# A change to a kernel

A Trainium2 kernel in raw Bass. Each change is traced through the code before it is run; then its result is given, and at the end why.

## The inputs

From the reference program:

~~~python
kernel_name = 'mk_decoder_preln_d2_seqx_r8_9673e3'
~~~

The reference program's inputs, by name, type and shape:

~~~text
x: float32 [32, 64, 256]
ctx_512: float32 [32, 64, 64]
L0_attn_Wq: float32 [256, 256]
L0_attn_Wk: float32 [256, 256]
L0_attn_Wv: float32 [256, 256]
L0_attn_Wp: float32 [256, 256]
L0_ffn_gate_w: float32 [64, 256]
L0_ffn_gu_w: float32 [64, 128, 256]
L0_ffn_dp_w: float32 [64, 256, 64]
L0_ffn_sh_gate_w: float32 [64, 256]
L0_ffn_sh_up_w: float32 [64, 256]
L0_ffn_sh_down_w: float32 [256, 64]
L0_ffn_sh_gate1_w: float32 [1, 256]
L1_attn_w_project: float32 [768, 256]
L1_attn_w_out: float32 [256, 256]
L1_xattn_Wq: float32 [2048, 256]
L1_xattn_w_kc_q: float32 [16, 128, 192]
L1_xattn_w_kc_kv: float32 [16, 128, 64]
L1_xattn_W_qr: float32 [16, 192, 64]
L1_xattn_W_kr: float32 [16, 64, 64]
L1_xattn_Wo: float32 [256, 2048]
L1_ffn_gate_w: float32 [256, 768]
L1_ffn_up_w: float32 [256, 768]
L1_ffn_down_w: float32 [768, 256]
L1_ffn_gate_scale: float32 [768]
L1_ffn_up_scale: float32 [768]
L1_ffn_down_scale: float32 [256]
~~~

## The kernel

This version passes the check below. Parts that the changes do not touch are left out, as marked.

~~~python
from collections import namedtuple
from contextlib import ExitStack
import concourse.bass as bass
from concourse import mybir
F32 = mybir.dt.float32
BF16 = mybir.dt.bfloat16
F16 = mybir.dt.float16
I32 = mybir.dt.int32
ALU = mybir.AluOpType
ACT = mybir.ActivationFunctionType
AX = mybir.AxisListType
P = 128
SEQ = 64
# ... lines 14 to 20 stand in the diff
KV = 8
CTX = 64
EXPERTS = 64
NE = EXPERTS + 2
PAIRS = NE // 2
WCOLS = 2 * DC * P + D
# ... lines 27 to 33 stand in the diff
DCQ = 192
EPS = 1e-5
ROUND = 1.5 * 2.0 ** 23
F8STEP = 1.5 * 2.0 ** 20
F8MIN = 2.0 ** -6
# ... lines 39 to 50 stand in the diff
l_q_ps l_q l_rope l_s_ps l_sub l_exp l_p l_pt_ps l_pt l_cT_ps l_cT l_o_ps
y_done out_stored
""".split()
Signals = namedtuple("Signals", SIGNALS)
STATS = (("bn", 6), ("mv", 2), ("ve", 1), ("rstd", 1), ("am", 1), ("sc", 1), ("dq", 1), ("c3", 3), ("mx", 48), ("mr", 48),
         ("rr", 48), ("rmax", 16), ("l", 32), ("rl", 32), ("m8", 8), ("nm", 1), ("sg", 1), ("a", 16), ("b", 16), ("c", 16))
Stats = namedtuple("Stats", [name for name, _ in STATS])
class Place:
    sem = last = i = None
# ... lines 60 to 83 stand in the diff
        cst = sb("cst", [P, C_END])
# ... lines 85 to 97 left out
        wsum = sb("wsum", [P, 16])
        wabs = wsum[:, 0:4]
# ... lines 100 to 129 stand in the diff
            at[0] += n
            return r
# ... lines 132 to 134 left out
        wout_s = region(P, DC * D).rearrange("p (c n) -> p c n", c=DC)
        fcols = 2 * DC * FFN + FC * D
# ... lines 137 to 153 stand in the diff
        wkckv_s = xT_hi[:, 0, :].bitcast(F32).rearrange("p (h n) -> p h n", h=HEADS)
        woT_s = sb("woT_pair", [P, 2, 2, D])
        DONE_B = BLOCKS * PAIRS
        block = ctx.enter_context(nc.Block())
        def b3(ap, n):
            return ap.unsqueeze(2).broadcast_to([ap.shape[0], ap.shape[1], n])
        def rep(ap, n):
            return ap.unsqueeze(1).broadcast_to([ap.shape[0], n, ap.shape[1]])
        def g16(ap, n):
            return ap.rearrange("p (h d) -> p h d", d=n)
        @block.sync
        def _(sp):
            for free in (S.h32, S.h_lo, S.s2_done):
                sp.sem_inc(free, 2)
            sp.sem_inc(S.acc_read, 1)
            sp.dma_start(cst[:], consts).then_inc(S.const_loaded, 16)
            sp.dma_start(mraw[:], maskb).then_inc(S.const_loaded, 16)
            sp.dma_start(l0raw, l0w).then_inc(S.l0_loaded, 16)
# ... lines 172 to 181 stand in the diff
            for dst, src in ((wproj_s, wproj), (wout_s, wout), (fsc, ffn_scale), (dsc, down_scale)):
                sp.dma_start(dst, src).then_inc(S.w1_loaded, 16)
            sp.dma_start(woT_s[:, 0], woT[:, 0]).then_inc(S.woT_even, 16)
            sp.dma_start(woT_s[:, 1], woT[:, 1]).then_inc(S.woT_odd, 16)
            for m in range(2, 8):
                sp.wait_ge(S.p_an_ps, m - 1)
                sp.dma_start(woT_s[:, m % 2], woT[:, m]).then_inc((S.woT_even, S.woT_odd)[m % 2], 16)
            sp.wait_ge(S.p_an_ps, 8)
            sp.dma_start(fraw, ffn_w).then_inc(S.f_loaded, 16)
            with sp.Fori(0, BLOCKS) as nb:
                sp.wait_ge(S.y_done, nb + 1)
                sp.dma_start(out[:, bass.ds(nb * TPB, TPB), :], x[:, bass.ds(nb * TPB, TPB), :]).then_inc(S.out_stored, 16)
            sp.wait_ge(S.out_stored, 16 * BLOCKS)
        @block.tensor
        def _(pe):
# ... lines 197 to 202 left out
            pe.wait_ge(S.consts_ready, 1)
            pe.wait_ge(S.prep, 1)
            pe.matmul(psW[0][:, 0:4], ones[:], wsum[:, 0:4], start=True, stop=True).then_inc(S.sums_ps, 1)
            pe.wait_ge(S.tern_ready, 1)
            def probs_T(u, exp_done, n, out_signal):
                pe.wait_ge(exp_done, n)
                transposes(psS[u], chunks(E[u], 8)).then_inc(out_signal, 1)
            with pe.Fori(0, TILES // SLOTS) as i:
                t = [SLOTS * i + u for u in slot]
                n = [SLOTS * i + (u + 1) for u in slot]
                for u in slot:
                    pe.wait_ge(S.a_xn, n[u])
# ... lines 215 to 218 left out
                for u in slot:
                    pe.wait_ge(S.a_xT, n[u])
# ... lines 221 to 246 left out
                for u in slot:
                    pe.wait_ge(S.a_yn, n[u])
                    transposes(psW[u], chunks(qkv[u], 2)).then_inc(S.a_yT_ps, 1)
# ... lines 250 to 254 left out
                for u in slot:
                    pe.wait_ge(S.x_xn, n[u])
                    pe.wait_ge(S.x_kv, n[u])
                    transposes(psW[u], chunks(xn[u], 2) + chunks(E[u], 2)).then_inc(S.x_opT_ps, 1)
# ... lines 259 to 264 stand in the diff
                                last = pe.matmul(psS[u][64 * b:64 * b + 64, 512 * r:512 * r + 512],
# ... lines 266 to 268 left out
                        last.then_inc((S.x_s_ps0, S.x_s_ps1)[c], 1)
                    for u in slot:
                        probs_T(u, (S.x_exp0, S.x_exp1)[c], n[u], (S.x_pt_ps0, S.x_pt_ps1)[c])
                    for u in slot:
                        pe.wait_ge((S.x_pt0, S.x_pt1)[c], n[u])
# ... lines 274 to 280 stand in the diff
                        last.then_inc((S.x_y_ps0, S.x_y_ps1)[c], 1)
                for u in slot:
                    pe.wait_ge(S.m_xn, n[u])
                    transposes(psW[u], chunks(xn[u], 2)).then_inc(S.m_xT_ps, 1)
                for u in slot:
                    pe.wait_ge(S.m_xT, n[u])
                    for c in range(DC):
# ... lines 288 to 305 stand in the diff
                pe.wait_ge(S.rwx_ready, g + 1)
# ... lines 307 to 310 left out
                last.then_inc(S.gu_ps, 1)
# ... lines 312 to 324 stand in the diff
                expert_in(nb, 0, 0)
# ... lines 326 to 330 left out
                expert_in(nb, PAIRS - 1, 0)
# ... lines 332 to 337 stand in the diff
                if m:
# ... lines 339 to 470 left out
        def _(act):
            def copy(o, i, **kw):
                return act.activation(o, i, ACT.Copy, **kw)
            act.wait_ge(S.const_loaded, 32)
            def pt_copy(u, ps_done, n, out_signal):
                act.wait_ge(ps_done, n)
                copy(PT[u].rearrange("p m q -> p (m q)"), psS[u]).then_inc(out_signal, 1)
            def values_bd(u, src, dst):
                for b in range(2):
                    for j in range(2):
                        last = copy(dst[64 * j:64 * j + 64, b, :, j, :], src[64 * b:64 * b + 64, :, j, :])
                return last
            act.wait_ge(S.pool_init, 1)
# ... lines 484 to 505 stand in the diff
                    act.wait_ge(S.a_yT_ps, n[u])
                    copy(opT[u][:, 0:2].rearrange("p c q -> p (c q)"), psW[u][:, 0:256]).then_inc(S.a_yT, 1)
                for u in slot:
# ... lines 509 to 513 left out
                    for b in range(2):
                        for j in range(2):
                            last = copy(vbx[u][64 * j:64 * j + 64, b, :, j, :], c3[64 * b:64 * b + 64])
# ... lines 517 to 527 stand in the diff
                    act.wait_ge(S.m_xT_ps, n[u])
                    copy(opT[u][:, 0:2].rearrange("p c q -> p (c q)"), psW[u][:, 0:256]).then_inc(S.m_xT, 1)
# ... lines 530 to 534 left out
                for u in slot:
# ... lines 536 to 542 stand in the diff
                act.activation(b_sg[s], PS[:, 3 * s, :], ACT.Silu, scale=1.0 / WSCALE).then_inc(S.sg, 1)
# ... lines 544 to 550 stand in the diff
                expert_unit(nb, PAIRS - 1, 0)
            for m in range(8):
                act.wait_ge(S.p_g_ps, m + 1)
                copy(E[0][0:96, 0:256], PS[0:96, 0, 0:256]).then_inc(S.p_g, 1)
                act.wait_ge(S.p_t_ps, m + 1)
                copy(E[0][:, 256:384], PS[:, 1, 0:128]).then_inc(S.p_t, 1)
# ... lines 557 to 562 stand in the diff
                nl = [SLOTS * i + (u + 1) for u in slot]
                for u in slot:
                    act.wait_ge(S.a_xT_ps, n[u])
                    copy(opT[u][:, 0:2].rearrange("p c q -> p (c q)"), psW[u][:, 0:256]).then_inc(S.a_xT, 1)
                for u in slot:
                    act.wait_ge(S.a_qkv_ps, n[u])
                    copy(qkv[u][:, 0:D], psW[u][:, 0:D], scale=HD ** -0.5)
                    copy(qkv[u][:, D:3 * D], psW[u][:, D:3 * D]).then_inc(S.a_qkv, 1)
                for u in slot:
                    act.wait_ge(S.a_qkv, n[u])
# ... lines 573 to 582 stand in the diff
                    act.wait_ge(S.a_yT_ps, n[u])
                    copy(opT[u][:, 0:2].rearrange("p c q -> p (c q)"), psW[u][:, 0:256]).then_inc(S.a_yT, 1)
                for u in slot:
# ... lines 586 to 592 stand in the diff
                    last.then_inc(S.x_vbd, 1)
                    act.wait_ge(S.x_opT, n[u])
# ... lines 595 to 598 left out
                    act.wait_ge(S.l_q_ps, nl[u])
# ... lines 600 to 606 stand in the diff
                    act.wait_ge(S.l_cT_ps, nl[u])
                    copy(kq[u], psS[u]).then_inc(S.l_cT, 1)
                for u in slot:
                    act.wait_ge(S.m_xT_ps, n[u])
                    copy(opT[u][:, 0:2].rearrange("p c q -> p (c q)"), psW[u][:, 0:256]).then_inc(S.m_xT, 1)
# ... lines 612 to 616 left out
            with act.Fori(0, BLOCKS) as nb:
                for m in range(FC):
                    s = m % 2
                    act.wait_ge(S.gu_ps, nb * FC + (DONE_B + m + 1))
                    act.activation(b_sg[s], PS[:, 3 * s, :], ACT.Silu, scale=fsc[:, m:m + 1]).then_inc(S.sg, 1)
                    act.wait_ge(S.h32, nb * FC + (DONE_B + m + 3))
                    act.wait_ge(S.s2_done, nb * FC + (DONE_B + m + 1))
                    copy(b_hi[s], b_h[s]).then_inc(S.h_hi, 1)
        @block.gpsimd
        def _(pool):
            pool.memset(nhalf[:], -0.5)
# ... lines 628 to 638 stand in the diff
            pool.tensor_copy(mbias[:], mraw[:])
            pool.tensor_copy(ident_h[:], ident).then_inc(S.consts_ready, 1)
            pool.wait_ge(S.consts_ready, 1)
            def rsqrt(u, var, n, rstd):
                pool.wait_ge(var, n)
                pool.tensor_tensor(T[u].rstd, T[u].ve, nhalf[:], ALU.pow).then_inc(rstd, 1)
# ... lines 645 to 675 left out
            with pool.Fori(0, BLOCKS) as nb:
# ... lines 677 to 679 left out
                with pool.Fori(0, (PAIRS - 3) // 2) as j:
                    for s in range(2):
                        pool.wait_ge(S.gu_ps, nb * PAIRS + 2 * j + (s + 1))
                        spread_routing(nb, 2 * j + (s + 2), s)
                        expert_lo(nb, 2 * j + s, s)
                pool.wait_ge(S.gu_ps, nb * PAIRS + (PAIRS - 2))
                spread_routing(nb, PAIRS - 1, 0)
                expert_lo(nb, PAIRS - 3, 0)
                expert_lo(nb, PAIRS - 2, 1)
# ... lines 689 to 696 stand in the diff
                nl = [SLOTS * i + (u + 1) for u in slot]
                for u in slot:
                    rsqrt(u, S.a_var, n[u], S.a_rstd)
                for u in slot:
                    pool.wait_ge(S.a_qkT, n[u])
# ... lines 702 to 721 left out
        def _(dve):
            at = Place()
            def step(ins):
                ins.then_inc(at.sem, 1)
                at.done += 1
            def mine():
                if at.done:
                    dve.wait_ge(at.sem, (SLOTS * at.steps) * at.i + (at.steps * at.u + at.done))
                else:
                    dve.wait_ge(at.last[0], (SLOTS * at.last[1]) * at.i + at.last[1] * (at.u + 1))
# ... lines 732 to 763 left out
            def xt(t):
                return x[:, bass.ds(t, 1), :].rearrange("p a d -> p (a d)")
            def norm(t, var, rstd, xn_done=None, after=None):
                def moments(u, n, mine):
                    if after is not None:
                        dve.wait_ge(after, n)
                        dve.sem_inc(S.dve_passed, 1)
                    step(dve.bn_stats(T[u].bn, xt(t[u])))
                    mine()
                    dve.sem_inc(S.dve_passed, 1)
                    step(dve.bn_aggr(T[u].mv, T[u].bn))
                    mine()
# ... lines 776 to 782 stand in the diff
                        ins.then_inc(xn_done, 1)
                return (moments, 2), (apply, 1 if xn_done is None else 0)
            def less_max(scores, sub_done):
                def stage(u, n, mine):
# ... lines 787 to 793 stand in the diff
                    dve.wait_ge(S.m_hi, n)
                    for c in range(DC):
                        last = dve.tensor_tensor(xT_lo[:, c, bass.ds(t[u] * P, P)], opT[u][:, c], xT_hi[:, c, bass.ds(t[u] * P, P)], ALU.subtract)
                    if done is None:
                        step(last)
                    else:
                        last.then_inc(done, 1)
                return stage, 0 if done else 1
            with dve.Fori(0, TILES // SLOTS) as i:
                t = [SLOTS * i + u for u in slot]
# ... lines 804 to 810 stand in the diff
                    step(dve.reciprocal(T[u].sc, T[u].am))
# ... lines 812 to 820 stand in the diff
                    ps = g16(psW[u][:, 0:3 * D], HD)
                    Eq = E[u][:, 0:3 * D]
# ... lines 823 to 835 left out
                    step(dve.tensor_tensor(g16(Eq, HD), ps, b3(T[u].rr, HD), ALU.mult))
# ... lines 837 to 860 stand in the diff
                    mine()
# ... lines 862 to 878 left out
                def quantize_o(u, n, mine):
# ... lines 880 to 895 left out
                    dve.tensor_tensor(xt(t[u]), xt(t[u]), E[u][:, 0:D], ALU.add).then_inc(S.a_done, 1)
# ... lines 897 to 912 stand in the diff
                    dve.wait_ge(S.m_lg_ps, n)
# ... lines 914 to 923 left out
                def weigh(u, n, mine):
# ... lines 925 to 939 left out
                    mine()
# ... lines 941 to 953 stand in the diff
                dve.scalar_tensor_tensor(b_a[s], PS[:, 3 * s + 1, :], 1.0 / WSCALE, b_sg[s], ALU.mult, ALU.mult).then_inc(S.prod, 1)
# ... lines 955 to 967 stand in the diff
            dve.tensor_scalar(fexp, fexp, F8MIN, F8STEP, ALU.max, ALU.mult).then_inc(S.prep, 1)
            dve.wait_ge(S.prep, 14)
            dve.tensor_tensor(fraw, fraw, fexp, ALU.add).then_inc(S.prep, 1)
            dve.wait_ge(S.prep, 15)
            dve.tensor_tensor(fraw, fraw, fexp, ALU.subtract).then_inc(S.prep, 1)
# ... lines 973 to 975 left out
            dve.tensor_tensor(fw16, fraw, fexp, ALU.add).then_inc(S.f_ready, 1)
            with dve.Fori(0, TILES // SLOTS) as i:
                t = [SLOTS * i + u for u in slot]
                n = [SLOTS * i + (u + 1 + TILES) for u in slot]
# ... lines 980 to 986 stand in the diff
                    mine()
                    dve.wait_ge(S.a_y_ps, n)
                    dve.tensor_tensor(g16(qkv[u][:, 0:D], HD), g16(psW[u][:, 0:D], HD), b3(T[u].rl[:, 0:16], HD), ALU.mult).then_inc(S.a_yn, 1)
                def attn_o(u, n, mine):
                    dve.wait_ge(S.a_o_ps, n)
# ... lines 992 to 1002 stand in the diff
                stages(stage_steps["c"], i, n,
# ... lines 1004 to 1006 left out
            with dve.Fori(0, BLOCKS) as nb:
                for m in range(FC):
                    s = m % 2
                    dve.wait_ge(S.sg, nb * FC + (DONE_B + m + 1))
# ... lines 1011 to 1019 stand in the diff
        return np.ascontiguousarray(w.reshape(-1, 128, w.shape[1]).transpose(1, 0, 2))
# ... lines 1021 to 1037 left out
    maskb[:, SEQ:] = np.tile(np.eye(SEQ), (1, 2))
# ... lines 1039 to 1044 left out
    ew = np.zeros((P, PAIRS, WCOLS), f)
    ew[:, :, :2 * D] = gu.reshape(PAIRS, 2, 2, 64, DC, P).transpose(5, 0, 2, 4, 1, 3).reshape(P, PAIRS, 2 * D)
    ew[:, :, 2 * D:] = dp.reshape(PAIRS, 2, D, 64).transpose(1, 3, 0, 2).reshape(P, PAIRS, D)
    return dict(
        x_in=np.ascontiguousarray(a["x"].reshape(TILES, P, D).transpose(1, 0, 2)),
        ctx_in=np.ascontiguousarray(a["ctx_512"].reshape(TILES, P, CTX).transpose(1, 0, 2)),
# ... lines 1051 to 1057 stand in the diff
        wkcqT=np.ascontiguousarray(a["L1_xattn_w_kc_q"].reshape(HEADS, P, 2, 96).transpose(3, 0, 2, 1)),
# ... lines 1059 to 1078 left out
~~~

## The check

Each version is built for the chip and then run in the instruction-level simulator with its race detector on. The run must end, and the outputs must be finite and agree with the reference within bounds. A version can fail by a data race, a semaphore race, a deadlock, NaN or inf, wrong values, a read of memory that it has not written, or a refusal by the build. The simulator fills memory that was never written with NaN and refuses most reads of bytes that still belong to an earlier tile.

## Change 1, to the kernel above

~~~diff
--- before.py
+++ after.py
@@ -14,7 +14,7 @@
 D = 256
 DC = D // P
 TILES = 16
-SLOTS = 2
+SLOTS = 4
 HEADS = 16
 HD = D // HEADS
 XHD = 8
@@ -27,7 +27,6 @@
 BLOCK = 512
 BLOCKS = TILES * P // BLOCK
 TPB = BLOCK // P
-CHUNK = PAIRS * WCOLS // TILES
 WSCALE = 64.0
 FFN = 768
 FC = FFN // P
@@ -39,12 +38,12 @@
 F8OVER = 3.4028234e38 / 460.0
 C_ID, C_M16, C_M8, C_COS, C_SIN, C_DQ, C_END = 0, 128, 136, 144, 208, 272, 320
 SIGNALS = """
-x_loaded ctx_loaded const_loaded l0_loaded wchunk_loaded w_hi w_lo router_loaded woT_even woT_odd
+x_loaded ctx_loaded const_loaded l0_loaded pair_even pair_odd w_hi w_lo router_loaded woT_even woT_odd
 pool_init consts_ready prep sums_ps tern_ready
 a_var a_rstd a_xn a_xT_ps a_xT a_qkv_ps a_qkv a_vbd a_qkT_ps a_qkT a_kbd a_s_ps a_sub a_exp a_w
 a_pt_ps a_pt a_y_ps a_yn a_yT_ps a_yT a_o_ps a_done
 x_var x_rstd x_xn x_kv x_vbd x_opT_ps x_opT x_kbd x_s_ps0 x_sub0 x_exp0 x_pt_ps0 x_pt0 x_y_ps0
-x_s_ps1 x_sub1 x_exp1 x_pt_ps1 x_pt1 x_y_ps1 x_done
+x_s_ps1 x_half x_sub1 x_exp1 x_pt_ps1 x_pt1 x_y_ps1 x_done
 m_var m_rstd m_xn m_xT_ps m_xT m_hi m_lg_ps m_negmax m_exp m_done
 dve_passed pe_passed pool_passed gu_ps rwx_ready sg prod h32 h_hi h_lo s2_done acc_read
 p_loaded p_g_ps p_g p_t_ps p_t p_an_ps p_an f_loaded f_ready w1_loaded kvd_zero
@@ -60,24 +59,24 @@
     steps = done = u = 0
 def build(nc, x_in, ctx_in, consts, maskb, l0w, router, experts, wproj, wout, wqrT, wkrT, wkcqT, wq,
           wkckv, woT, ffn_w, ffn_scale, down_scale, out):
+    nc.disable_value_cache = True
     with ExitStack() as ctx:
         def sb(name, shape, dt=F32):
             return ctx.enter_context(nc.sbuf_tensor(name, shape, dt))
         S = Signals(*(ctx.enter_context(nc.semaphore(name)) for name in SIGNALS))
-        stage_steps = {ph: [ctx.enter_context(nc.semaphore(f"{ph}_steps{k}")) for k in range(c)] for ph, c in (("a", 18), ("c", 8))}
+        stage_steps = {ph: [ctx.enter_context(nc.semaphore(f"{ph}_steps{k}")) for k in range(c)] for ph, c in (("a", 19), ("c", 8))}
         PS = ctx.enter_context(nc.psum_tensor("PS", [P, 8, 512], F32))
-        psS = [PS[:, 4 * u:4 * u + 2, :].rearrange("p a n -> p (a n)") for u in range(SLOTS)]
-        psW = [PS[:, 4 * u + 2:4 * u + 4, :].rearrange("p a n -> p (a n)") for u in range(SLOTS)]
+        psS = psW = [PS[:, 2 * u:2 * u + 2, :].rearrange("p a n -> p (a n)") for u in range(SLOTS)]
         x = sb("x", [P, TILES, D])
         ctxs = sb("ctxs", [P, TILES, CTX])
         wreg = sb("wreg", [P, PAIRS * WCOLS])
-        w_hi = wreg[:, 0:PAIRS * WCOLS // 2].bitcast(F16)
-        w_lo = wreg[:, PAIRS * WCOLS // 2:].bitcast(F16)
+        w_hi = wreg[:].bitcast(F16)
+        w_lo = w_hi[:, WCOLS:]
         xT_hi = sb("xT_hi", [P, DC, TILES * P], F16)
         xT_lo = sb("xT_lo", [P, DC, TILES * P], F16)
         rw_hi = sb("rw_hi", [P, TILES, NE], F16)
         rw_lo = sb("rw_lo", [P, TILES, NE], F16)
-        wstage = sb("wstage", [P, CHUNK])
+        wstage = sb("wstage", [P, 2, WCOLS])
         tern = sb("tern", [P, DC, 3 * D], BF16)
         ternp = sb("ternp", [P, DC, D])
         rout = sb("rout", [P, DC, EXPERTS + 1])
@@ -100,30 +99,42 @@
         wmul = wsum[:, 4:8]
         wdq = wsum[:, 8:11]
         slot = range(SLOTS)
-        xn = [sb(f"xn{u}", [P, D]) for u in slot]
-        qi = [sb(f"qi{u}", [P, D], BF16) for u in slot]
-        qiT = [sb(f"qiT{u}", [P, DC, P], BF16) for u in slot]
-        qkv = [sb(f"qkv{u}", [P, 3 * D]) for u in slot]
-        opT = [sb(f"opT{u}", [P, 4, P]) for u in slot]
-        kbd = [sb(f"kbd{u}", [P, 2, 2, 8, SEQ]) for u in slot]
-        PT = [kbd[u][:, 0].rearrange("p b h s -> p (b h s)").rearrange("p (m q) -> p m q", q=P) for u in slot]
-        kq = [kbd[u][:, 1].rearrange("p b h s -> p (b h s)") for u in slot]
-        E = [sb(f"E{u}", [P, HEADS * SEQ]) for u in slot]
-        vbd = [sb(f"vbd{u}", [P, 2, 8, 2, HD]) for u in slot]
-        vbx = [sb(f"vbx{u}", [P, 2, KV, 2, XHD]) for u in slot]
-        st = [sb(f"st{u}", [P, 352]) for u in slot]
+        end = [PAIRS * WCOLS]
+        def per_slot(name, n):
+            parts = []
+            for u in slot:
+                if u < 2:
+                    parts.append(sb(f"{name}{u}", [P, n])[:])
+                else:
+                    end[0] -= n
+                    parts.append(wreg[:, end[0]:end[0] + n])
+            return parts
+        xn = per_slot("xn", D)
+        qi = [r.bitcast(BF16) for r in per_slot("qi", D // 2)]
+        qiT = [r.bitcast(BF16).rearrange("p (c q) -> p c q", c=DC) for r in per_slot("qiT", DC * P // 2)]
+        qkv = per_slot("qkv", 3 * D)
+        opT = [r.rearrange("p (c q) -> p c q", c=4) for r in per_slot("opT", 4 * P)]
+        kbd_flat = per_slot("kbd", 4 * 8 * SEQ)
+        kbd = [r.rearrange("p (c b h s) -> p c b h s", c=2, b=2, h=8) for r in kbd_flat]
+        PT = [r[:, 0:2 * 8 * SEQ].rearrange("p (m q) -> p m q", q=P) for r in kbd_flat]
+        kq = [r[:, 2 * 8 * SEQ:] for r in kbd_flat]
+        E = per_slot("E", HEADS * SEQ)
+        vbd_flat = per_slot("vbd", 2 * 8 * 2 * HD)
+        vbx_flat = per_slot("vbx", 2 * KV * 2 * XHD)
+        vbd = [r.rearrange("p (b m j d) -> p b m j d", b=2, m=8, j=2) for r in vbd_flat]
+        vbx = [r.rearrange("p (b m j d) -> p b m j d", b=2, m=KV, j=2) for r in vbx_flat]
+        st = per_slot("st", sum(n for _, n in STATS))
         def stat(u):
             ends = [sum(n for _, n in STATS[:k + 1]) for k in range(len(STATS))]
             return Stats(*(st[u][:, end - n:end] for end, (_, n) in zip(ends, STATS)))
         T = [stat(u) for u in slot]
-        kflat = [kbd[u][:].rearrange("p c b h s -> p (c b h s)") for u in slot]
-        b_sg = [kflat[u][:, 0:512] for u in slot]
-        b_a = [kflat[u][:, 512:1024] for u in slot]
-        b_h = [kflat[u][:, 1024:1536] for u in slot]
-        b_hi = [kflat[u][:, 1536:1792].bitcast(F16) for u in slot]
-        b_lo = [kflat[u][:, 1792:2048].bitcast(F16) for u in slot]
-        b_rw = [qkv[u][:, 0:512].bitcast(F16).rearrange("p (k a c) -> p k a c", k=2, a=TPB) for u in slot]
-        l0raw = w_lo[:, 0:4 * DC * D * 2].bitcast(F32).rearrange("p (m c n) -> p m c n", m=4, c=DC)
+        b_sg = [r[:, 0:512] for r in kbd_flat]
+        b_a = [r[:, 512:1024] for r in kbd_flat]
+        b_h = [r[:, 1024:1536] for r in kbd_flat]
+        b_hi = [r[:, 1536:1792].bitcast(F16) for r in kbd_flat]
+        b_lo = [r[:, 1792:2048].bitcast(F16) for r in kbd_flat]
+        b_rw = [r[:, 0:512].bitcast(F16).rearrange("p (k a c) -> p k a c", k=2, a=TPB) for r in qkv]
+        l0raw = wreg[:, 0:4 * DC * D].rearrange("p (m c n) -> p m c n", m=4, c=DC)
         at = [0]
         def region(parts, n):
             r = wreg[0:parts, at[0]:at[0] + n]
@@ -137,17 +148,18 @@
         fw16 = region(P, fcols // 2).bitcast(F16)
         fsc = region(P, 2 * FC)
         dsc = region(P, D)
+        kvd = [region(P, 512).rearrange("p (k b n) -> p k b n", k=2, b=2) for _ in slot]
+        assert at[0] <= end[0], (at[0], end[0])
         mark = at[0]
         wqrT_s = region(64, HEADS * DCQ).rearrange("p (h n) -> p h n", h=HEADS)
         wkrT_s = region(64, HEADS * CTX).rearrange("p (h n) -> p h n", h=HEADS)
         wkcqT_s = region(96, HEADS * 2 * P).rearrange("p (h c n) -> p h c n", h=HEADS, c=2)
         wq_s = region(P, HEADS * D).rearrange("p (h n) -> p h n", h=HEADS)
         assert at[0] <= PAIRS * WCOLS, at[0]
-        kvd = [region(P, 512).rearrange("p (k b n) -> p k b n", k=2, b=2) for _ in slot]
-        assert at[0] <= PAIRS * WCOLS, at[0]
         at[0] = mark
         fraw = region(P, fcols)
         fexp = region(P, fcols)
+        assert at[0] <= PAIRS * WCOLS, at[0]
         fw_g = fw16[:, 0:DC * FFN].rearrange("p (c n) -> p c n", c=DC)
         fw_u = fw16[:, DC * FFN:2 * DC * FFN].rearrange("p (c n) -> p c n", c=DC)
         fw_d = fw16[:, 2 * DC * FFN:].rearrange("p (m n) -> p m n", m=FC)
@@ -172,10 +184,14 @@
             sp.dma_start(x[:], x_in).then_inc(S.x_loaded, 16)
             sp.dma_start(ctxs[:], ctx_in).then_inc(S.ctx_loaded, 16)
             sp.dma_start(rout[:], router).then_inc(S.router_loaded, 16)
-            sp.dma_start(wstage[:], experts[:, 0, :]).then_inc(S.wchunk_loaded, 16)
-            with sp.Fori(0, TILES - 1) as t:
-                sp.wait_ge(S.w_lo, t + 1)
-                sp.dma_start(wstage[:], experts[:, t + 1, :]).then_inc(S.wchunk_loaded, 16)
+            for p in range(2):
+                sp.dma_start(wstage[:, p], experts[:, p, :]).then_inc((S.pair_even, S.pair_odd)[p], 16)
+            with sp.Fori(0, (PAIRS - 3) // 2) as j:
+                for s in range(2):
+                    sp.wait_ge(S.w_lo, 2 * j + (s + 1))
+                    sp.dma_start(wstage[:, s], experts[:, bass.ds(2 * j + (s + 2), 1), :].rearrange("p a n -> p (a n)")).then_inc((S.pair_even, S.pair_odd)[s], 16)
+            sp.wait_ge(S.w_lo, PAIRS - 2)
+            sp.dma_start(wstage[:, 0], experts[:, PAIRS - 1, :]).then_inc(S.pair_even, 16)
             sp.wait_ge(S.s2_done, 2 + BLOCKS * PAIRS)
             for dst, src in ((wqrT_s, wqrT), (wkrT_s, wkrT), (wkcqT_s, wkcqT), (wq_s, wq), (wkckv_s, wkckv)):
                 sp.dma_start(dst, src).then_inc(S.p_loaded, 16)
@@ -259,6 +275,8 @@
                 for c in range(DC):
                     for u in slot:
                         pe.wait_ge(S.x_kbd, n[u])
+                        if c:
+                            pe.wait_ge(S.x_half, n[u])
                         pe.sem_inc(S.pe_passed, 1)
                         for b in range(2):
                             for r in range(2):
@@ -274,7 +292,7 @@
                         pe.wait_ge(S.x_vbd, n[u])
                         for m in range(8):
                             for b in range(2):
-                                last = pe.matmul(psW[u][64 * b:64 * b + 64, P * c + 16 * m:P * c + 16 * m + 16],
+                                last = pe.matmul(psW[u][64 * b:64 * b + 64, 16 * m:16 * m + 16],
                                                  PT[u][:, m, 64 * b:64 * b + 64],
                                                  vbx[u][:, b, 4 * c + m // 2].rearrange("p j d -> p (j d)"),
                                                  start=True, stop=True)
@@ -288,18 +306,19 @@
                         last = pe.matmul(psW[u][:, 512:512 + EXPERTS + 1], opT[u][:, c], rout[:, c], start=(c == 0), stop=(c == DC - 1))
                     last.then_inc(S.m_lg_ps, 1)
             pe.wait_ge(S.m_done, TILES)
-            pe.wait_ge(S.w_lo, TILES)
-            pe.wait_ge(S.w_hi, TILES)
             pe.wait_ge(S.pool_init, 1)
             acc = [PS[:, 6 + k // 2, 256 * (k % 2):256 * (k % 2) + 256] for k in range(TPB)]
             def expert_in(nb, p, s):
                 g = nb * PAIRS + p
+                if isinstance(nb, int):
+                    pe.wait_ge(S.w_hi, p + 1)
+                    pe.wait_ge(S.w_lo, p + 1)
                 pe.wait_ge(S.h32, g + 1)
                 for h in range(2):
                     o = PS[:, 3 * s + h, :]
                     k = 0
                     for c in range(DC):
-                        w = p * WCOLS + (h * DC + c) * P
+                        w = p * (2 * WCOLS) + (h * DC + c) * P
                         for wt, xt in ((w_hi, xT_hi), (w_hi, xT_lo), (w_lo, xT_hi)):
                             pe.matmul(o, wt[:, bass.ds(w, P)], xt[:, c, bass.ds(nb * BLOCK, BLOCK)], start=(k == 0), stop=(k == 5))
                             k += 1
@@ -312,13 +331,13 @@
             def expert_out(nb, p, s):
                 pe.wait_ge(S.h_lo, nb * PAIRS + p + 3)
                 pe.wait_ge(S.h_hi, nb * PAIRS + p + 1)
-                w = p * WCOLS + 2 * DC * P
+                w = p * (2 * WCOLS) + 2 * DC * P
                 for tb in range(TPB):
                     for h, wt in ((b_hi, w_hi), (b_hi, w_lo), (b_lo, w_hi)):
                         last = pe.matmul(acc[tb], h[s][:, tb * P:tb * P + P], wt[:, bass.ds(w, D)],
                                          start=False, stop=False, skip_group_check=True)
                 last.then_inc(S.s2_done, 1)
-            with pe.Fori(0, BLOCKS) as nb:
+            def experts_block(nb):
                 pe.wait_ge(S.acc_read, nb + 1)
                 for k in range(2):
                     pe.matmul(PS[:, 6 + k, :], zeros[:, 0:P], zeros[:], start=True, stop=True, skip_group_check=True)
@@ -332,6 +351,9 @@
                 expert_out(nb, PAIRS - 3, 0)
                 expert_out(nb, PAIRS - 2, 1)
                 expert_out(nb, PAIRS - 1, 0)
+            experts_block(0)
+            with pe.Fori(1, BLOCKS) as nb:
+                experts_block(nb)
             pe.wait_ge(S.acc_read, BLOCKS + 1)
             pe.wait_ge(S.p_loaded, 16 * 5)
             for m in range(8):
@@ -484,22 +506,18 @@
             with act.Fori(0, TILES // SLOTS) as i:
                 t = [SLOTS * i + u for u in slot]
                 n = [SLOTS * i + (u + 1) for u in slot]
-                def split_hi(u):
-                    act.wait_ge(S.wchunk_loaded, SLOTS * 16 * i + 16 * (u + 1))
-                    copy(w_hi[:, bass.ds(t[u] * CHUNK, CHUNK)], wstage[:], scale=WSCALE).then_inc(S.w_hi, 1)
                 for u in slot:
                     act.wait_ge(S.a_xT_ps, n[u])
-                    copy(qiT[u][:].rearrange("p c q -> p (c q)"), psW[u].bitcast(BF16)[:, 0:DC * P]).then_inc(S.a_xT, 1)
+                    copy(qiT[u].rearrange("p c q -> p (c q)"), psW[u].bitcast(BF16)[:, 0:DC * P]).then_inc(S.a_xT, 1)
                 for u in slot:
                     act.wait_ge(S.a_qkv, n[u])
                     v = qkv[u][:, 2 * D:3 * D].rearrange("p (m j d) -> p m j d", j=2, d=HD)
                     values_bd(u, v, vbd[u]).then_inc(S.a_vbd, 1)
                     act.wait_ge(S.a_qkT_ps, n[u])
-                    copy(opT[u][:].rearrange("p c q -> p (c q)"), psW[u][:, 0:512]).then_inc(S.a_qkT, 1)
+                    copy(opT[u].rearrange("p c q -> p (c q)"), psW[u][:, 0:512]).then_inc(S.a_qkT, 1)
                 for u in slot:
                     act.wait_ge(S.a_sub, n[u])
-                    act.activation(E[u][:], E[u][:], ACT.Exp).then_inc(S.a_exp, 1)
-                split_hi(0)
+                    act.activation(E[u], E[u], ACT.Exp).then_inc(S.a_exp, 1)
                 for u in slot:
                     pt_copy(u, S.a_pt_ps, n[u], S.a_pt)
                 for u in slot:
@@ -517,11 +535,11 @@
                     last.then_inc(S.x_vbd, 1)
                 for u in slot:
                     act.wait_ge(S.x_opT_ps, n[u])
-                    copy(opT[u][:].rearrange("p c q -> p (c q)"), psW[u][:, 0:512]).then_inc(S.x_opT, 1)
+                    copy(opT[u].rearrange("p c q -> p (c q)"), psW[u][:, 0:512]).then_inc(S.x_opT, 1)
                 for c in range(DC):
                     for u in slot:
                         act.wait_ge((S.x_sub0, S.x_sub1)[c], n[u])
-                        act.activation(E[u][:], E[u][:], ACT.Exp).then_inc((S.x_exp0, S.x_exp1)[c], 1)
+                        act.activation(E[u], E[u], ACT.Exp).then_inc((S.x_exp0, S.x_exp1)[c], 1)
                     for u in slot:
                         pt_copy(u, (S.x_pt_ps0, S.x_pt_ps1)[c], n[u], (S.x_pt0, S.x_pt1)[c])
                 for u in slot:
@@ -536,7 +554,9 @@
                     act.wait_ge(S.m_negmax, n[u])
                     act.activation(E[u][:, 128:128 + EXPERTS], E[u][:, 0:EXPERTS], ACT.Exp, bias=T[u].nm)
                     act.activation(T[u].sg, E[u][:, EXPERTS:EXPERTS + 1], ACT.Exp, scale=-1.0).then_inc(S.m_exp, 1)
-                split_hi(1)
+            def split_hi(p, s):
+                act.wait_ge((S.pair_even, S.pair_odd)[s], 8 * (p - s) + 16)
+                copy(w_hi[:, bass.ds(p * (2 * WCOLS), WCOLS)], wstage[:, s], scale=WSCALE).then_inc(S.w_hi, 1)
             def expert_unit(nb, p, s):
                 g = nb * PAIRS + p
                 act.wait_ge(S.gu_ps, g + 1)
@@ -544,7 +564,17 @@
                 act.wait_ge(S.h32, g + 3)
                 act.wait_ge(S.s2_done, g + 1)
                 copy(b_hi[s], b_h[s]).then_inc(S.h_hi, 1)
-            with act.Fori(0, BLOCKS) as nb:
+            act.wait_ge(S.m_done, TILES)
+            split_hi(0, 0)
+            split_hi(1, 1)
+            with act.Fori(0, (PAIRS - 3) // 2) as j:
+                for s in range(2):
+                    split_hi(2 * j + (s + 2), s)
+                    expert_unit(0, 2 * j + s, s)
+            split_hi(PAIRS - 1, 0)
+            for p in range(PAIRS - 3, PAIRS):
+                expert_unit(0, p, p % 2)
+            with act.Fori(1, BLOCKS) as nb:
                 with act.Fori(0, (PAIRS - 1) // 2) as j:
                     for s in range(2):
                         expert_unit(nb, 2 * j + s, s)
@@ -557,6 +587,7 @@
                 act.wait_ge(S.p_an_ps, m + 1)
                 copy(A_w[:, :, P * m:P * m + P], PS[:, 2, 0:256].rearrange("p (c n) -> p c n", c=DC))
                 copy(N_w[:, m], PS[:, 3, 0:D]).then_inc(S.p_an, 1)
+            act.wait_ge(S.kvd_zero, 2 * SLOTS - 2)
             with act.Fori(0, TILES // SLOTS) as i:
                 t = [SLOTS * i + u for u in slot]
                 n = [SLOTS * i + (u + 1 + TILES) for u in slot]
@@ -573,10 +604,10 @@
                     v = qkv[u][:, 2 * D:3 * D].rearrange("p (m j d) -> p m j d", j=2, d=HD)
                     values_bd(u, v, vbd[u]).then_inc(S.a_vbd, 1)
                     act.wait_ge(S.a_qkT_ps, n[u])
-                    copy(opT[u][:].rearrange("p c q -> p (c q)"), psW[u][:, 0:512]).then_inc(S.a_qkT, 1)
+                    copy(opT[u].rearrange("p c q -> p (c q)"), psW[u][:, 0:512]).then_inc(S.a_qkT, 1)
                 for u in slot:
                     act.wait_ge(S.a_sub, n[u])
-                    act.activation(E[u][:], E[u][:], ACT.Exp).then_inc(S.a_exp, 1)
+                    act.activation(E[u], E[u], ACT.Exp).then_inc(S.a_exp, 1)
                 for u in slot:
                     pt_copy(u, S.a_pt_ps, n[u], S.a_pt)
                 for u in slot:
@@ -586,7 +617,6 @@
                     act.wait_ge(S.x_opT_ps, n[u])
                     copy(opT[u][:, 0:3].rearrange("p c q -> p (c q)"), psW[u][:, 0:384]).then_inc(S.x_opT, 1)
                 for u in slot:
-                    act.wait_ge(S.kvd_zero, 1)
                     for b in range(2):
                         for j in range(2):
                             last = copy(kvd[u][64 * j:64 * j + 64, 1, b, 64 * j:64 * j + 64], E[u][64 * b:64 * b + 64, 0:64])
@@ -600,7 +630,7 @@
                     copy(kq[u], psS[u]).then_inc(S.l_q, 1)
                 for u in slot:
                     act.wait_ge(S.l_sub, nl[u])
-                    act.activation(E[u][:], E[u][:], ACT.Exp).then_inc(S.l_exp, 1)
+                    act.activation(E[u], E[u], ACT.Exp).then_inc(S.l_exp, 1)
                 for u in slot:
                     pt_copy(u, S.l_pt_ps, nl[u], S.l_pt)
                 for u in slot:
@@ -628,11 +658,10 @@
             pool.memset(zeros[:], 0.0)
             pool.memset(ones[:], 1.0)
             for u in slot:
-                pool.memset(vbd[u][:], 0.0)
-                pool.memset(vbx[u][:], 0.0)
+                pool.memset(vbd_flat[u], 0.0)
+                pool.memset(vbx_flat[u], 0.0)
             pool.memset(rw_hi[:], 0.0)
-            last = pool.memset(rw_lo[:], 0.0)
-            last.then_inc(S.pool_init, 1)
+            pool.memset(rw_lo[:], 0.0).then_inc(S.pool_init, 1)
             pool.wait_ge(S.pool_init, 1)
             pool.wait_ge(S.const_loaded, 32)
             pool.tensor_copy(ident_b[:], ident)
@@ -689,8 +718,10 @@
                 expert_lo(nb, PAIRS - 1, 0)
             pool.wait_ge(S.acc_read, BLOCKS + 1)
             for u in slot:
-                last = pool.memset(kvd[u], 0.0)
-            last.then_inc(S.kvd_zero, 1)
+                pool.memset(kvd[u], 0.0).then_inc(S.kvd_zero, 1)
+            pool.wait_ge(S.f_ready, 1)
+            for u in range(2, SLOTS):
+                pool.memset(vbd_flat[u], 0.0).then_inc(S.kvd_zero, 1)
             with pool.Fori(0, TILES // SLOTS) as i:
                 t = [SLOTS * i + u for u in slot]
                 n = [SLOTS * i + (u + 1 + TILES) for u in slot]
@@ -776,7 +807,7 @@
                     dve.tensor_scalar(T[u].ve, T[u].mv[:, 1:2], EPS, None, ALU.add).then_inc(var, 1)
                 def apply(u, n, mine):
                     dve.wait_ge(rstd, n)
-                    ins = dve.tensor_scalar(xn[u][:], xt(t[u]), T[u].mv[:, 0:1], T[u].rstd, ALU.subtract, ALU.mult)
+                    ins = dve.tensor_scalar(xn[u], xt(t[u]), T[u].mv[:, 0:1], T[u].rstd, ALU.subtract, ALU.mult)
                     if xn_done is None:
                         step(ins)
                     else:
@@ -787,7 +818,7 @@
                     dve.wait_ge(scores[0], scores[1][u])
                     step(dve.tensor_reduce(T[u].rmax, g16(psS[u], SEQ), AX.X, ALU.max))
                     mine()
-                    dve.tensor_tensor(g16(E[u][:], SEQ), g16(psS[u], SEQ), b3(T[u].rmax, SEQ), ALU.subtract).then_inc(sub_done, 1)
+                    dve.tensor_tensor(g16(E[u], SEQ), g16(psS[u], SEQ), b3(T[u].rmax, SEQ), ALU.subtract).then_inc(sub_done, 1)
                 return stage, 1
             def split_x(t, done):
                 def stage(u, n, mine):
@@ -804,7 +835,7 @@
                 n = [SLOTS * i + (u + 1) for u in slot]
                 def quantize_x(u, n, mine):
                     mine()
-                    step(dve.tensor_reduce(T[u].am, xn[u][:], AX.X, ALU.max, apply_absolute_value=True))
+                    step(dve.tensor_reduce(T[u].am, xn[u], AX.X, ALU.max, apply_absolute_value=True))
                     mine()
                     step(dve.tensor_scalar(T[u].am, T[u].am, EPS, None, ALU.max))
                     mine()
@@ -812,9 +843,9 @@
                     mine()
                     step(dve.tensor_scalar(T[u].sc, T[u].sc, 127.0, None, ALU.mult))
                     mine()
-                    step(dve.tensor_scalar(E[u][:, 0:D], xn[u][:], T[u].sc, ROUND, ALU.mult, ALU.add))
-                    mine()
-                    dve.tensor_scalar(qi[u][:], E[u][:, 0:D], ROUND, None, ALU.subtract).then_inc(S.a_xn, 1)
+                    step(dve.tensor_scalar(E[u][:, 0:D], xn[u], T[u].sc, ROUND, ALU.mult, ALU.add))
+                    mine()
+                    dve.tensor_scalar(qi[u], E[u][:, 0:D], ROUND, None, ALU.subtract).then_inc(S.a_xn, 1)
                     step(dve.tensor_scalar(T[u].c3, wdq, T[u].am, None, ALU.mult))
                 def quantize_qkv(u, n, mine):
                     w3 = [ap.rearrange("p (a h) -> p a h", a=3) for ap in (T[u].mx, T[u].mr, T[u].rr)]
@@ -837,24 +868,17 @@
                     mine()
                     step(dve.tensor_scalar(Eq, Eq, ROUND, ROUND, ALU.add, ALU.subtract))
                     mine()
-                    dve.tensor_tensor(g16(qkv[u][:], HD), g16(Eq, HD), b3(T[u].mx, HD), ALU.mult).then_inc(S.a_qkv, 1)
+                    dve.tensor_tensor(g16(qkv[u], HD), g16(Eq, HD), b3(T[u].mx, HD), ALU.mult).then_inc(S.a_qkv, 1)
                 def quantize_probs(u, n, mine):
                     dve.wait_ge(S.a_exp, n)
-                    step(dve.tensor_reduce(T[u].l[:, 0:16], g16(E[u][:], SEQ), AX.X, ALU.add))
-                    mine()
-                    step(dve.tensor_scalar(E[u][:], E[u][:], 127.0, ROUND, ALU.mult, ALU.add))
-                    mine()
-                    dve.tensor_scalar(E[u][:], E[u][:], ROUND, None, ALU.subtract).then_inc(S.a_w, 1)
+                    step(dve.tensor_reduce(T[u].l[:, 0:16], g16(E[u], SEQ), AX.X, ALU.add))
+                    mine()
+                    step(dve.tensor_scalar(E[u], E[u], 127.0, ROUND, ALU.mult, ALU.add))
+                    mine()
+                    dve.tensor_scalar(E[u], E[u], ROUND, None, ALU.subtract).then_inc(S.a_w, 1)
                     step(dve.tensor_scalar(T[u].l[:, 0:16], T[u].l[:, 0:16], 127.0, None, ALU.mult))
                     mine()
                     step(dve.reciprocal(T[u].rl[:, 0:16], T[u].l[:, 0:16]))
-                def split_lo(u):
-                    def stage(slot_, n_, mine):
-                        if slot_ == u:
-                            dve.wait_ge(S.w_hi, n_)
-                            dve.scalar_tensor_tensor(w_lo[:, bass.ds(t[u] * CHUNK, CHUNK)], wstage[:], WSCALE, w_hi[:, bass.ds(t[u] * CHUNK, CHUNK)],
-                                                     ALU.mult, ALU.subtract).then_inc(S.w_lo, 1)
-                    return stage
                 def quantize_y(u, n, mine):
                     s = T[u]
                     ps = g16(psW[u][:, 0:D], HD)
@@ -897,16 +921,22 @@
                 def cross_sum(c):
                     def stage(u, n, mine):
                         dve.wait_ge((S.x_exp0, S.x_exp1)[c], n)
-                        step(dve.tensor_reduce(T[u].l[:, 16 * c:16 * c + 16], g16(E[u][:], SEQ), AX.X, ALU.add))
+                        step(dve.tensor_reduce(T[u].l[:, 16 * c:16 * c + 16], g16(E[u], SEQ), AX.X, ALU.add))
                     return stage
-                def cross_out(u, n, mine):
-                    mine()
-                    step(dve.reciprocal(T[u].rl, T[u].l))
-                    mine()
-                    dve.wait_ge(S.x_y_ps1, n)
-                    step(dve.tensor_tensor(g16(E[u][:, 0:D], XHD), g16(psW[u][:, 0:D], XHD), b3(T[u].rl, XHD), ALU.mult))
-                    mine()
-                    dve.tensor_tensor(xt(t[u]), xt(t[u]), E[u][:, 0:D], ALU.add).then_inc(S.x_done, 1)
+                def cross_half(c):
+                    def stage(u, n, mine):
+                        mine()
+                        step(dve.reciprocal(T[u].rl[:, 16 * c:16 * c + 16], T[u].l[:, 16 * c:16 * c + 16]))
+                        mine()
+                        dve.wait_ge((S.x_y_ps0, S.x_y_ps1)[c], n)
+                        o = dve.tensor_tensor(g16(qkv[u][:, P * c:P * c + P], XHD), g16(psW[u][:, 0:P], XHD), b3(T[u].rl[:, 16 * c:16 * c + 16], XHD), ALU.mult)
+                        if c == 0:
+                            o.then_inc(S.x_half, 1)
+                        else:
+                            step(o)
+                            mine()
+                            dve.tensor_tensor(xt(t[u]), xt(t[u]), qkv[u][:, 0:D], ALU.add).then_inc(S.x_done, 1)
+                    return stage, 1 + c
                 def route(u, n, mine):
                     s = T[u]
                     lg, ex, rep8, sel = E[u][:, 0:64], E[u][:, 128:192], E[u][:, 256:320], E[u][:, 320:384]
@@ -941,13 +971,18 @@
                     dve.tensor_tensor(row[1], E[u][:, 128:193], row[0], ALU.subtract).then_inc(S.m_done, 1)
                 stages(stage_steps["a"], i, n,
                        *norm(t, S.a_var, S.a_rstd), (quantize_x, 6), (quantize_qkv, 8), less_max((S.a_s_ps, n), S.a_sub), (quantize_probs, 4),
-                       (split_lo(0), 0), (quantize_y, 8), (quantize_o, 7),
+                       (quantize_y, 8), (quantize_o, 7),
                        *norm(t, S.x_var, S.x_rstd, S.x_xn, S.a_done),
-                       less_max((S.x_s_ps0, n), S.x_sub0), (cross_sum(0), 1), less_max((S.x_s_ps1, n), S.x_sub1), (cross_sum(1), 1), (cross_out, 2),
-                       *norm(t, S.m_var, S.m_rstd, S.m_xn, S.x_done), split_x(t, None), (route, 4), (weigh, 7), (split_lo(1), 0))
+                       less_max((S.x_s_ps0, n), S.x_sub0), (cross_sum(0), 1), cross_half(0), less_max((S.x_s_ps1, n), S.x_sub1), (cross_sum(1), 1), cross_half(1),
+                       *norm(t, S.m_var, S.m_rstd, S.m_xn, S.x_done), split_x(t, None), (route, 4), (weigh, 7))
             acc = PS[:, 6:8, :].rearrange("p a n -> p (a n)")
             def rows(nb):
                 return x[:, bass.ds(nb * TPB, TPB), :].rearrange("p a d -> p (a d)")
+            def split_lo(p, s):
+                w = p * (2 * WCOLS)
+                dve.wait_ge(S.w_hi, p + 1)
+                dve.scalar_tensor_tensor(w_lo[:, bass.ds(w, WCOLS)], wstage[:, s], WSCALE, w_hi[:, bass.ds(w, WCOLS)],
+                                         ALU.mult, ALU.subtract).then_inc(S.w_lo, 1)
             def expert_unit(nb, p, s):
                 g = nb * PAIRS + p
                 dve.wait_ge(S.sg, g + 1)
@@ -955,13 +990,25 @@
                 dve.wait_ge(S.prod, g + 1)
                 dve.wait_ge(S.h_lo, g + 1)
                 dve.tensor_tensor(b_h[s], PS[:, 3 * s + 2, :], b_a[s], ALU.mult).then_inc(S.h32, 1)
-            with dve.Fori(0, BLOCKS) as nb:
+            def add_block(nb):
+                dve.wait_ge(S.s2_done, nb * PAIRS + (PAIRS + 2))
+                dve.scalar_tensor_tensor(rows(nb), acc, 1.0 / WSCALE, rows(nb), ALU.mult, ALU.add).then_inc(S.acc_read, 1)
+            split_lo(0, 0)
+            split_lo(1, 1)
+            with dve.Fori(0, (PAIRS - 3) // 2) as j:
+                for s in range(2):
+                    split_lo(2 * j + (s + 2), s)
+                    expert_unit(0, 2 * j + s, s)
+            split_lo(PAIRS - 1, 0)
+            for p in range(PAIRS - 3, PAIRS):
+                expert_unit(0, p, p % 2)
+            add_block(0)
+            with dve.Fori(1, BLOCKS) as nb:
                 with dve.Fori(0, (PAIRS - 1) // 2) as j:
                     for s in range(2):
                         expert_unit(nb, 2 * j + s, s)
                 expert_unit(nb, PAIRS - 1, 0)
-                dve.wait_ge(S.s2_done, nb * PAIRS + (PAIRS + 2))
-                dve.scalar_tensor_tensor(rows(nb), acc, 1.0 / WSCALE, rows(nb), ALU.mult, ALU.add).then_inc(S.acc_read, 1)
+                add_block(nb)
             dve.wait_ge(S.f_loaded, 16)
             dve.tensor_scalar(fexp.bitcast(I32), fraw.bitcast(I32), 0x7F800000, None, ALU.bitwise_and).then_inc(S.prep, 1)
             dve.wait_ge(S.prep, 13)
@@ -980,7 +1027,7 @@
                 nl = [SLOTS * i + (u + 1) for u in slot]
                 def sums(u, n, mine):
                     dve.wait_ge(S.a_exp, n)
-                    step(dve.tensor_reduce(T[u].l[:, 0:16], g16(E[u][:], SEQ), AX.X, ALU.add))
+                    step(dve.tensor_reduce(T[u].l[:, 0:16], g16(E[u], SEQ), AX.X, ALU.add))
                     mine()
                     step(dve.reciprocal(T[u].rl[:, 0:16], T[u].l[:, 0:16]))
                 def attn_y(u, n, mine):
@@ -992,11 +1039,11 @@
                     dve.tensor_tensor(xt(t[u]), xt(t[u]), psW[u][:, 512:768], ALU.add).then_inc(S.a_done, 1)
                 def latent_probs(u, n, mine):
                     dve.wait_ge(S.l_exp, nl[u])
-                    step(dve.tensor_reduce(T[u].l[:, 0:16], g16(E[u][:], SEQ), AX.X, ALU.add))
+                    step(dve.tensor_reduce(T[u].l[:, 0:16], g16(E[u], SEQ), AX.X, ALU.add))
                     mine()
                     step(dve.reciprocal(T[u].rl[:, 0:16], T[u].l[:, 0:16]))
                     mine()
-                    dve.tensor_tensor(g16(E[u][:], SEQ), g16(E[u][:], SEQ), b3(T[u].rl[:, 0:16], SEQ), ALU.mult).then_inc(S.l_p, 1)
+                    dve.tensor_tensor(g16(E[u], SEQ), g16(E[u], SEQ), b3(T[u].rl[:, 0:16], SEQ), ALU.mult).then_inc(S.l_p, 1)
                 def latent_o(u, n, mine):
                     dve.wait_ge(S.l_o_ps, nl[u])
                     dve.tensor_tensor(xt(t[u]), xt(t[u]), psW[u][:, 512:768], ALU.add).then_inc(S.x_done, 1)
@@ -1011,9 +1058,9 @@
                     dve.wait_ge(S.h_lo, nb * FC + (DONE_B + m + 1))
                     dve.scalar_tensor_tensor(b_h[s], PS[:, 3 * s + 1, :], fsc[:, FC + m:FC + m + 1], b_sg[s], ALU.mult, ALU.mult).then_inc(S.h32, 1)
                 dve.wait_ge(S.s2_done, nb * FC + (DONE_B + FC + 2))
-                dve.tensor_tensor(E[0][:].rearrange("p (a d) -> p a d", d=D), acc.rearrange("p (a d) -> p a d", d=D), rep(dsc, TPB), ALU.mult).then_inc(S.acc_read, 1)
+                dve.tensor_tensor(E[0].rearrange("p (a d) -> p a d", d=D), acc.rearrange("p (a d) -> p a d", d=D), rep(dsc, TPB), ALU.mult).then_inc(S.acc_read, 1)
                 dve.wait_ge(S.acc_read, nb + (BLOCKS + 2))
-                dve.tensor_tensor(rows(nb), rows(nb), E[0][:], ALU.add).then_inc(S.y_done, 1)
+                dve.tensor_tensor(rows(nb), rows(nb), E[0], ALU.add).then_inc(S.y_done, 1)
 def _layouts(a):
     import numpy as np
     def rows128(w):
@@ -1051,7 +1098,7 @@
         consts=consts, maskb=maskb,
         l0w=np.ascontiguousarray(np.stack([rows128(a[f"L0_attn_{k}"].T) for k in ("Wq", "Wk", "Wv", "Wp")], axis=1)),
         router=rows128(np.concatenate([a["L0_ffn_gate_w"], a["L0_ffn_sh_gate1_w"]]).T),
-        experts=ew.reshape(P, TILES, CHUNK),
+        experts=ew,
         wproj=rows128(a["L1_attn_w_project"].T), wout=rows128(a["L1_attn_w_out"].T),
         wqrT=np.ascontiguousarray(a["L1_xattn_W_qr"].transpose(2, 0, 1)),
         wkrT=np.ascontiguousarray(a["L1_xattn_W_kr"].transpose(2, 0, 1)),
~~~

### Trace

1. Inventory in diff order.
   - SLOTS goes 2 to 4 and CHUNK goes.
   - `wchunk_loaded` becomes `pair_even`/`pair_odd`, `x_half` is added, and "a" step semaphores go 18 to 19.
   - The value cache is disabled. `psS = psW` is two banks per slot.
   - `w_hi`/`w_lo` interleave over `wreg`, and `wstage` is [P, 2, 768].
   - Slots 2 and 3 are carved from the end of `wreg`. `l0raw` moves to its start and `kvd` in front of `mark`.
   - SP loads experts by pair. PE waits on `x_half` for c=1, writes y at column 0, and waits on `w_hi`/`w_lo` per pair in block 0.
   - ACT and DVE move the splits into block 0.
   - Pool zeroes kvd, then vbd of slots 2 and 3, on `kvd_zero`.
   - `cross_half` replaces `cross_out`. Other edits only drop `[:]`.

2. Space. `wreg` has 33*768 = 25344 words. One slot takes 256+128+128+768+512+2048+1024+512+256 = 5632, plus `st` = 298, so 5930. Two take 11860, so `end[0]` = 13484. The small regions stay under it by `assert at[0] <= end[0]`; the largest printed are fw16 2304 and kvd 2048. Outside `wreg`, slots 0 and 1 keep their size and `wstage` falls from 1584 to 1536 words. No growth.

3. Do the interleaved weights collide? Pair p has hi at halfwords 1536p to 1536p+767. `w_lo = w_hi[:, WCOLS:]`, so lo is the next 768. For p=32, lo starts at 49152+768 = 49920 and ends at 50688, the exact size. PE's `w = p * (2 * WCOLS) + ...` matches. `l0raw` is words 0 to 2047, clear of the slots at 13484 and up. The first weight write there comes after `m_done`, long after `tern_ready`.

4. When does ACT overwrite slots 2 and 3 with weights? `act.wait_ge(S.m_done, TILES)` precedes `split_hi(0, 0)`. Tile 15's m_done follows x, router logits, exp and weighing, which consume all the slot operands. DVE's `split_lo` waits `w_hi`, so it inherits that. The experts use indices 0 and 1 of `b_sg`, `b_h` and `b_rw`, which are separate tensors. Closed.

5. Staging, by hand. The loop has (33-3)//2 = 15 trips.
   - SP loads pairs 0 and 1. At j=0, s=0 it waits w_lo ≥ 1 and loads pair 2 into half 0; at j=14, s=1 it waits 30 and loads pair 31. Then it waits 31 and loads pair 32.
   - ACT's threshold `8 * (p - s) + 16` is 16 for pairs 0 and 1, 32 for 2 and 3, 48 for 4, and 272 for pair 32, the seventeenth even load. Correct.
   - Half s is rewritten only after its w_lo, which itself follows w_hi, so both readers are done. Each parity semaphore has one load in flight, which answers the Trainium skill's DMA warning that two transfers on one semaphore can fill each other's count.

6. Does block 0 deadlock? ACT runs split 0, 1, 2, then unit 0. DVE runs the same order. Split 2 needs pair 2, hence w_lo ≥ 1, which DVE gives before its split 2. PE's expert_in(0) needs w_hi and w_lo ≥ 1. Unit 0 then sees gu_ps. In the middle, split p+2 needs only the split of p, which precedes it on both queues. The tail is split 32, then units 30, 31, 32 with halves 0, 1, 0. PE waits `p + 1` for each pair. Blocks 1 to 3 read weights already waited for. No cycle.

7. PSUM with `psS = psW`, four slots times two banks = all eight. Phase A, slot u:
   - qkv is read by DVE up to `a_qkv`; the transposes and ACT's copy come before scores.
   - Scores are read before `a_sub`; probabilities return to the same banks after `a_w`; y follows `a_pt`; yT follows `a_yn`.
   - The printed chain serialises each reuse; the waits behind `a_kbd` stand in left-out lines.
   - `sums_ps` now uses bank 0, and PE waits `tern_ready` after it.

8. Cross attention. Old y0 sat in psW while scores 1 filled psS; now they share. Could scores 1 destroy y0? PE has `if c: pe.wait_ge(S.x_half, n[u])`, and DVE increments `x_half` on the multiply that reads psW. For trip 0 the value reaches 1 to 4, on the last trip 13 to 16, equal to n[u]. DVE's order is less_max 0, sum 0, half 0, less_max 1, so `x_half` needs nothing from c=1. Closed.

9. `cross_half` writes `qkv`. Is anything still reading it? q, k and v were consumed in self attention before a_done. The half result waits for x_y_ps0, which PE issues after `x_vbd`, so ACT's value copies are complete whatever their source. The final add reads both halves; half 0 reached DVE again through x_half, PE's scores and x_s_ps1, and half 1 by `step(o)` and `mine()`. The steps are 1 and 2, matching `1 + c`. Stages with steps: 6 to quantize_probs, y, o, x moments (9), less 0, sum 0, half 0, less 1, sum 1, half 1 (15), m moments, split_x, route, weigh = 19. It matches.

10. Phase C storage. `fraw` and `fexp` cover 9216 words after `mark` and may overlap slots 2 and 3. Who could touch those slots early?
    - Pool waits f_ready before zeroing vbd 2 and 3. ACT waits kvd_zero at 2*4-2 = 6, which is 4 kvd plus 2 vbd memsets, the full count.
    - PE starts on slot data that DVE signals.
    - DVE's own first write there is `T[2].bn`. Slot 0's `bn_stats` is followed by `mine()`, a completion wait on an instruction later than the fw16 cast. The Trainium skill calls the DVE queue strict FIFO, with each operation waiting for the previous pipeline to empty, so the cast's reads are finished.
    vbd off-diagonals destroyed by weights are rezeroed; vbx is not used in phase C, since kvd replaces it.

11. kvd in its new place. Pool's memset waits acc_read BLOCKS+1, after the last s2_done, so the weights below are dead. The p-weights begin at `mark`, past kvd. The second half is written by ACT only after the wait for 6. Closed.

12. Operands. DVE's split is SBUF to SBUF with fp16 output, ACT's copy likewise, and Pool touches only SBUF. The views become access patterns of the same shape; `PT` and `kq` give words 0 to 1023 and 1024 to 2047 as before.

13. Weighing. Left-out slot loops and PE's phase C waits are not printed, and some doubt stays there. The riskiest new access is PE's c=1 score write over y0, closed by `pe.wait_ge(S.x_half, n[u])`; the phase C reuse of `wreg` is closed by f_ready and the wait for 6. No printed line leads to a failure, so the forecast is a pass.

Verdict before the run: it passes the check (chance of passing: 80 in 100).

### Result

The version failed with a data race.

~~~text
RaceCondition: Single-core race (core 0)
READ(ctxs) without proper synchronization with prior op WRITE(ctxs) that updates ctx_loaded to 16, but this READ only waited on ctx_loaded >= 0. The prior op is SDMA packets on HWDGE queue of SP (qSPDynamicHW) engines 0,1,2,3,4,5,6,7,8,9,10,11,12,13,14,15 (#4 on engine 0).
Prior Instruction I-60 :  SP DMACopy out=[dt.float32@ctxs_set:[[1024, 128], [1, 1024]]] in=[dt.float32@ctx_in_dram_set:[[1024, 128], [1, 1024]]] queue=qSPDynamicHW mode=Copy oob_is_err=True cce_op=AluOpType.bypass single_packet=False ant_dge_precooked=True  update:S[ctx_loaded]+=16
Current Instruction I-4819 : ACT Activation out=[dt.float32@E0_set:[[1024, 128], [1, 256]]] in=[dt.float32@ctxs_set:R[Activation_tmp_4817][[1024, 128], [8, 8], [0, 4], [1, 8]], 0, 1, 0] func=ActivationFunctionType.Copy  update:S[x_kv]++1
~~~

## Trying a fix

The ACT copy that fills a [128, 256] view of `E0` and increments `x_kv` reads `ctxs`, but nothing orders it after SP's load; the message's `ctx_loaded >= 0` means that no wait counts, while the load brings 16. In the old trip 0, `split_hi(0)` stood before this copy and waited for `wchunk_loaded` 16. SP issues that load after those of `ctxs` and `rout`, on the same queue, and its increments land after earlier writes of the same engines, so ACT likely inherited the order. The change moved the splits behind `m_done`, removing it. ACT needs its own wait for `ctx_loaded` 16; before the loop, one wait covers every slot and phase C. `rout` is the same slip: PE inherited that load through ACT's later `a_pt`, and no router wait is printed. PE needs `router_loaded` 16.

~~~diff
--- before.py
+++ after.py
@@ -221,4 +221,5 @@
             pe.matmul(psW[0][:, 0:4], ones[:], wsum[:, 0:4], start=True, stop=True).then_inc(S.sums_ps, 1)
             pe.wait_ge(S.tern_ready, 1)
+            pe.wait_ge(S.router_loaded, 16)
             def probs_T(u, exp_done, n, out_signal):
                 pe.wait_ge(exp_done, n)
@@ -504,4 +505,5 @@
                 return last
             act.wait_ge(S.pool_init, 1)
+            act.wait_ge(S.ctx_loaded, 16)
             with act.Fori(0, TILES // SLOTS) as i:
                 t = [SLOTS * i + u for u in slot]
~~~

Both loads are issued by SP before its first wait on another engine, and each semaphore receives 16 once, so the waits cannot deadlock and full counts cover all engines. If a left-out line already waits for the router, the second wait is redundant. Storage and stage counts stay unchanged. The remaining risk is a later fault of the change that this early race hid, in phase C's reuse of `wreg` or in left-out slot code; a pass is likelier. Chance of passing: 77 in 100.

The patched version passed the check.

The run confirms that the patched version passes the check; it was not run on a chip. The ACT wait cures the reported fault, and the patch gives up no part of the change. A wait just before the `x_kv` copy, in left-out lines, would likely leave ACT's earlier work free of it. The PE wait was not tested alone: that PE inherited the router load through `a_pt` guesses at left-out lines, so that hunk is not proven.

## Why change 1 failed

A read of bytes that a DMA on SP's queue wrote needs a wait that covers that DMA; the race message shows this for `ctxs`. Before the change, the first-trip wait on the later `wstage` load gave that cover. These loads have 128 partitions, so by the Trainium skill's DMA page they use 16 engines, and an engine's semaphore write lands after all its earlier writes.

A chip could be harmed: nothing orders the read, and per that page only the full 16 means landed.

The trace in hindsight. Step 5 followed the new `pair_even`/`pair_odd` thresholds but never asked what the removed `act.wait_ge(S.wchunk_loaded, SLOTS * 16 * i + 16 * (u + 1))` did for other buffers. Step 4 looked at the moved split only from its new place behind `m_done`. Step 1's "Other edits only drop `[:]`" was also too broad: it left out the host's `experts=ew` and ACT's `kvd_zero` wait, which moved in front of the phase C loop. Step 2's claim that slots 0 and 1 keep their size is false: their `st` falls from 352 to 298 words, though its "No growth" holds. Steps 8 and 9 went through cross attention without asking who waits for `ctxs`, and step 13 named the wrong riskiest access.

Printed lines pointed to it: ACT's printed prologue waits for `const_loaded` and `pool_init`, not `ctx_loaded`. Asking which wait covers the first reader of each of `x`, `ctxs` and `rout` would have raised the question, although the `ctxs` read itself stands in left-out lines.

Step 10 leans on FIFO and drain. The skill's VectorE page warns that the drain is not a data-visibility fence; the completion wait in `mine()` is the firmer part there. The counts of 298, 5930, 13484, 272 and 19 recompute correctly.

To carry over. When a change moves or removes a wait on a DMA's semaphore, list the earlier full-width loads on the same queue and check that each engine's first reader is still ordered, by its own wait or through another engine, after a full wait on its own load's semaphore or on one that covers it.
